# A change to a kernel

A Trainium2 kernel in raw Bass. Each change is traced through the code before it is run; then its result is given, and at the end why.

## The inputs

From the reference program:

~~~python
kernel_name = 'mk_gnn_resnorm_d4_gnn_r32_e98fc3'
~~~

The reference program's inputs, by name, type and shape:

~~~text
x: float32 [50000, 128]
src: int32 [25000]
dst: int32 [25000]
edge_weight: float32 [25000]
L0_gnn_Wm: float32 [257, 128]
L0_gnn_bm: float32 [128]
L0_gnn_W1: float32 [256, 128]
L0_gnn_b1: float32 [128]
L0_gnn_W2: float32 [128, 128]
L0_gnn_b2: float32 [128]
L1_gnn_W_src: float32 [3, 128, 128]
L1_gnn_W_dst: float32 [3, 128, 128]
L1_gnn_att: float32 [3, 128]
L1_gnn_bias: float32 [3, 128]
L2_gnn_weight: float32 [128, 256]
L2_gnn_bias: float32 [128]
L3_gnn_W1: float32 [128, 128]
L3_gnn_as1: float32 [4, 32]
L3_gnn_ad1: float32 [4, 32]
L3_gnn_b1: float32 [128]
L3_gnn_W2: float32 [128, 128]
L3_gnn_as2: float32 [4, 32]
L3_gnn_ad2: float32 [4, 32]
L3_gnn_b2: float32 [128]
L3_gnn_W3: float32 [128, 512]
L3_gnn_as3: float32 [4, 128]
L3_gnn_ad3: float32 [4, 128]
L3_gnn_b3: float32 [128]
~~~

## The kernel

This version passes the check below. Parts that the changes do not touch are left out, as marked.

~~~python
import concourse.bass as bass
from concourse import mybir
from contextlib import ExitStack
F32 = mybir.dt.float32
I32 = mybir.dt.int32
U8 = mybir.dt.uint8
BF16 = mybir.dt.bfloat16
ALU = mybir.AluOpType
ACT = mybir.ActivationFunctionType
P = 128
N, E = 50000, 25000
CH = 512
TILES = CH // P
DL, EL = 4, 5
NCH = -(-N // (CH * DL)) * DL
ECH = -(-E // (CH * EL)) * EL
NP, EP = NCH * CH, ECH * CH
DIT, EIT = NCH // DL, ECH // EL
NT = EP // P
RP = NT // 2
TAB = NP + EP
# ... lines 22 to 27 left out
CREDIT = 2 * EL
ENGINES = 5
STOP = 99
DEBUG = ()
class Stage:
    def __init__(self, sem):
        self.sem = sem
# ... lines 35 to 46 stand in the diff
        def sb(name, shape, dt=F32):
            return ctx.enter_context(nc.sbuf_tensor(name, shape, dt))
        def sem(name):
            return ctx.enter_context(nc.semaphore(name))
        def dram(name, shape, dt=F32):
            kind = "ExternalOutput" if name in dbg else "Internal"
            return nc.dram_tensor(name, shape, dt, kind=kind).ap()
        node_row = dram("node_row", [NP, 1], I32)
        table = [None] + [dram(f"table{i}", [TAB, P]) for i in range(1, 8)]
# ... lines 56 to 58 left out
        work = sb("work", [P, EP + 4 * EL * CH])
# ... lines 60 to 66 left out
        def rows(buf):
            return buf.rearrange("p (j f) -> p j f", j=TILES)
# ... lines 69 to 87 left out
        mats = {nm: sb(nm, [P, P]) for nm in
                "Wd0 Ws0 W1a W1b W2 Wz gS0 gS1 gS2 gD0 gD1 gD2 gB0 gB1 gB2 Wa Wx V1 V2 q0 q1 q2 q3 V3m".split()}
        c = {nm: sb("c_" + nm, [P, 1]) for nm in "bm b1 bz gb0 gb1 gb2 att0 att1 att2 natt0 natt1 natt2 vb1 vb2".split()}
        bc = {"gb2": sb("bc_gb2", [P, P])}
        bias3 = {nm: sb("bias_" + nm, [PARTS * 32, P], BF16) for nm in "b2 l2 b3".split()}
        ones3 = sb("ones3", [PARTS * 32, P], BF16)
        ww = sb("ww", [1, P])
        asd = {k: sb(f"asd{k}", [P, 2 * HEADS]) for k in (1, 2, 3)}
        src8 = {k: sb(f"src8{k}", [P, 2 * HEADS]) for k in (1, 2, 3)}
        dst8 = {k: sb(f"dst8{k}", [P, 2 * HEADS]) for k in (1, 2, 3)}
        block_mask = sb("block_mask", [P, HEADS])
        st = sb("st", [P, EL, TILES, 6])
        mv = sb("mv", [P, EL, TILES, 2])
        sd = sb("sd", [P, EL, TILES])
# ... lines 102 to 107 stand in the diff
        frow = sb("frow", [1, 2 * NT])
        erow = sb("erow", [1, 2 * NT + 2])
        ccol = sb("ccol", [RP, 4])
        def tmp(i):
            return work[0:RP, EP + i * 2 * P:EP + (i + 1) * 2 * P]
        T = {nm: tmp(i) for i, nm in enumerate("e s d f b t m w c u di dm".split())}
        bank = [ctx.enter_context(nc.psum_tensor(f"bank{i}", [P, CH], F32)) for i in range(8)]
        def stages(text):
            return {nm: Stage(sem(nm)) for nm in text.split()}
        all_stages = []
        def stage_set(prefix, text):
# ... lines 119 to 131 stand in the diff
        GA = stage_set("g_", "idx pre a self b la lb e row stored")
        LA = stage_set("l_", "idx gT a e row stored")
        CA = stage_set("c_", "g h t v relu r rows state")
        CM = stage_set("m_", "idx g t v c stored")
        C3 = stage_set("h_", "g h sum t v carry z")
        TL = stage_set("t_", "o y xt x r g state idx")
        s_spread = sem("spread")
# ... lines 139 to 146 left out
        def lane_sems(name, lanes):
            return [sem(f"{name}{l}") for l in range(lanes)]
        s_z = lane_sems("z_loaded", DL)
        s_zo = lane_sems("dense_store", DL)
        s_in = lane_sems("load", EL)
# ... lines 152 to 158 left out
        s_sync = sem("sync_step")
        s_zg, s_zs = sem("x_gathered"), sem("x_stored")
        s_settle, s_cz = sem("vector_step"), sem("carry_cleared")
        s_st = lane_sems("store", EL)
        block = ctx.enter_context(nc.Block())
        def at(it, lane):
# ... lines 165 to 167 left out
        def num(use, it, lane):
            return use * ECH + it * EL + lane
        def turn(use, it, per=1):
# ... lines 171 to 174 left out
        def end_phase(eng, last=False):
            phase_no[eng.engine] = phase_no.get(eng.engine, 0) + 1
            eng.drain().then_inc(s_phase, 1)
            if not last:
                eng.wait_ge(s_phase, ENGINES * phase_no[eng.engine])
                eng.nop()
        def settle(eng, s):
            eng.sem_inc(s, 1)
# ... lines 183 to 186 left out
        def rows4(src, mat, dst):
            for j in range(TILES):
                ins = nc.tensor.matmul(dst[:, j * P:(j + 1) * P], src[:, j * P:(j + 1) * P], mat[:, :],
                                       start=True, stop=True)
            return ins
        def bias_rows(nm, dst):
            four = bias3[nm][:, :].unsqueeze(1).to_broadcast([PARTS * 32, TILES, P])
            nc.tensor.matmul(dst.rearrange("p (j f) -> p j f", j=TILES), ones3[:, :], four, start=True, stop=False)
        def rows4_add(src, mat, dst, stop):
            for j in range(TILES):
                ins = nc.tensor.matmul(dst[:, j * P:(j + 1) * P], src[:, j * P:(j + 1) * P], mat[:, :],
                                       start=False, stop=stop and j == TILES - 1)
            return ins
# ... lines 200 to 230 left out
        for nm, v in (("b2", a["L0_gnn_b2"]), ("l2", a["L2_gnn_bias"]), ("b3", a["L3_gnn_b3"])):
# ... lines 232 to 241 left out
        def setup_sync(sp):
            for dst, src in col_loads:
                sp.dma_start(dst, src).then_inc(s_const, 16)
            with nc.allow_non_contiguous_dma(reason="1024 elements of the last layer's attention vectors"):
                for dst, src in loads:
                    sp.dma_start(dst, src).then_inc(s_w, 16)
            with sp.Fori(0, 5) as it:
                for l in range(2):
                    sp.wait_ge(s_mask, mask_stage.done(it * 2 + l) - 2)
# ... lines 251 to 254 left out
        def chain(eng, s):
            n = [0]
            def link(ins):
                n[0] += 1
                ins.then_inc(s, 1)
                eng.wait_ge(s, n[0])
            return link
        def setup_vector(dve):
            v = nc.vector
            link = chain(dve, s_dve)
            dve.sem_inc(s_mask, CREDIT)
            for stage in all_stages:
                dve.sem_inc(stage.sem, CREDIT)
            for l in range(EL):
                dve.sem_inc(s_st[l], 16)
            for nm in ("t0", "f0", "y0", "stored"):
                dve.sem_inc(D[nm].sem, D[nm].per_round)
# ... lines 272 to 318 left out
            link(v.tensor_tensor(mats["V3m"][:, :], mats["q0"][:, :], mats["q1"][:, :], ALU.add))
            link(v.tensor_tensor(mats["V3m"][:, :], mats["V3m"][:, :], mats["q2"][:, :], ALU.add))
            link(v.tensor_tensor(mats["V3m"][:, :], mats["V3m"][:, :], mats["q3"][:, :], ALU.add))
# ... lines 322 to 326 left out
            link(v.tensor_copy(mats["Wx"][:, :], turned[:, P:2 * P]))
            v.tensor_copy(tcol[:, 0:1], tcol[:, 1:2]).then_inc(s_set, 1)
            dve.wait_ge(s_setp, 2)
            b3 = bank[3]
# ... lines 331 to 345 left out
        def setup_tensor(pe):
# ... lines 347 to 355 left out
            b3 = bank[3]
# ... lines 357 to 371 left out
        def setup_pool(pool):
# ... lines 373 to 377 left out
            g.iota(slot_row, pattern=[[P, NT]], base=NP, channel_multiplier=1).then_inc(s_seta, 1)
            g.iota(node_iota, pattern=[[1, NP // P]], base=0, channel_multiplier=NP // P).then_inc(s_seta, 1)
# ... lines 380 to 383 left out
        def map_pool(pool):
# ... lines 385 to 417 left out
            for i, (cols, target) in enumerate(((src_col, staged), (dst_col, own[0]))):
                with pool.Fori(0, EIT) as it:
# ... lines 420 to 423 left out
                    settle(pool, s_dsc)
                    for l in range(EL):
                        for j in range(TILES):
                            pool.indirect_dma_start(rows(B[l])[:, j, :], None, a["x"],
                                                    bass.IndirectOffsetOnAxis(ap=idx[l][:, j:j + 1], axis=0))\
                                .then_inc(s_zg, 16)
                    pool.wait_ge(s_zg, it * (16 * EL * TILES) + 16 * EL * TILES * (1 + i * EIT))
                    settle(pool, s_dsc)
                    for l in range(EL):
                        pool.dma_start(slot_rows(target, at(it, l)), rows(B[l])).then_inc(s_zs, 16)
                    pool.wait_ge(s_zs, it * (16 * EL) + 16 * EL * (1 + i * EIT))
# ... lines 435 to 563 stand in the diff
                last.then_inc(LN["out"].sem, 1)
        def over_rows(vec):
# ... lines 566 to 601 stand in the diff
                for f, lag in free:
                    pool.wait_ge(f.sem, f.done(n - lag))
                    settle(pool, s_dsc)
                nc.gpsimd.tensor_copy(IDX[par][l][:, :], cols[:, bass.ds(it * (EL * TILES) + l * TILES, TILES)])\
                  .then_inc(stage.sem, 1)
                pool.wait_ge(stage.sem, stage.done(n))
                settle(pool, s_dsc)
                for j in range(TILES):
                    pool.indirect_dma_start(rows((into or GG)[par][l])[:, j, :], None, source,
# ... lines 611 to 613 left out
        def gathered(eng, phase, k, i2, par, l):
            before = sum(dmas("gathered", *p) for p in FULL_ORDER[:FULL_ORDER.index((phase, k))])
            eng.wait_ge(s_gather[par][l], i2 * (16 * TILES) + (16 * before * (EIT // 2) + 16 * TILES))
        def wait_chunk(eng, stage, n):
            eng.wait_ge(stage.sem, stage.done(n))
        def spread_mask(e0):
            return same[:, bass.ds(e0 + 1, CH)]
        def put_state(dve, src, it, l, signal):
            e0 = at(it, l)
            nc.vector.scalar_tensor_tensor(state[:, bass.ds(e0, CH)], spread_mask(e0), 0.0, src,
                                           ALU.is_equal, ALU.mult).then_inc(signal.sem, 1)
# ... lines 625 to 639 left out
        def dmas(what, phase, k):
            return {"store": {"first": 2, "scores2": 2, "scores4": 2, "combine": 1, "mean": 2},
                    "load": {"first": 1, "combine": 1, "heads": 1},
                    "load_own": {"first": 1, "combine": 2 if k == 2 else 1, "mean": 1, "heads": 2},
                    "gathered": {"scores2": TILES, "mean": TILES, "scores4": TILES}}[what].get(phase, 0)
        def landed(what, phase, k, it):
            before = sum(dmas(what, *p) for p in FULL_ORDER[:FULL_ORDER.index((phase, k))])
            per = dmas(what, phase, k)
            return it * (16 * per) + 16 * (before * EIT + per + (what == "store"))
        def rows_free(sp, phase, k, it, l):
            sp.wait_ge(s_st[l], landed("store", phase, k, it) - 16 * dmas("store", phase, k))
            settle(sp, s_sync)
        def stores_landed(sp, phase, k):
            for l in range(EL):
                sp.wait_ge(s_st[l], landed("store", phase, k, EIT - 1))
        def tail_vector(dve, k, it, into, feat, out_rows=H, res=H, par=None):
            for l in range(EL):
# ... lines 657 to 668 stand in the diff
                nc.scalar.activation(to, bank[l][:, :], ACT.Copy).then_inc(TL["x"].sem, 1)
            for l in range(EL if k in MAT_USE else 0):
                wait_chunk(act, TL["r"], num(MAT_USE[k], it, l))
                nc.scalar.activation(rows_to[l], bank[l][:, :], ACT.Copy).then_inc(TL["g"].sem, 1)
        def tail_tensor(pe, k, it, feat):
            for l in range(EL):
                wait_chunk(pe, LNS["out"], num(k, it, l))
                transpose4(H[l], bank[l]).then_inc(TL["xt"].sem, 1)
            for l in range(EL if k in MAT_USE else 0):
                wait_chunk(pe, TL["x"], num(k, it, l))
                rows4(feat[l], mats[TAILS[k]["mat"]], bank[l]).then_inc(TL["r"].sem, 1)
        def tail_sync(sp, k, it, rows_from):
            tl = TAILS[k]
            for l in range(EL):
                wait_chunk(sp, LNS["out"], num(k, it, l))
                settle(sp, s_sync)
                target, base = tl["keep"]
                sp.dma_start(slot_rows(target, at(it, l), base), rows(H[l])).then_inc(s_st[l], 16)
            for l in range(EL if k in MAT_USE else 0):
                wait_chunk(sp, TL["g"], num(MAT_USE[k], it, l))
                settle(sp, s_sync)
                sp.dma_start(slot_rows(tl["to"], at(it, l), NP), rows(rows_from[l])).then_inc(s_st[l], 16)
# ... lines 691 to 693 left out
        def first_sync(sp, use):
            with sp.Fori(0, EIT) as it:
                for l in range(EL):
                    rows_free(sp, "first", 0, it, l)
                    sp.dma_start(rows(G[l]), slot_rows(staged, at(it, l))).then_inc(s_in[l], 16)
                    sp.dma_start(rows(H[l]), slot_rows(own[0], at(it, l))).then_inc(s_in2[l], 16)
# ... lines 700 to 705 left out
        def first_tensor(pe, use):
            t = nc.tensor
            with pe.Fori(0, EIT) as it:
                for l in range(EL):
                    pe.wait_ge(s_in[l], landed("load", "first", 0, it))
                    wait_chunk(pe, TL["g"], num(0, it, l) - EL)
                    transpose4(G[l], bank[l]).then_inc(E0["gT"].sem, 1)
                for l in range(EL):
                    pe.wait_ge(s_in2[l], landed("load_own", "first", 0, it))
# ... lines 715 to 727 left out
                for l in range(EL):
                    wait_chunk(pe, E0["r"], num(0, it, l))
                    bias_rows("b2", bank[l])
                    rows4_add(A[l], mats["W2"], bank[l], True).then_inc(TL["o"].sem, 1)
                tail_tensor(pe, 0, it, A)
        def first_scalar(act, use):
            with act.Fori(0, EIT) as it:
                for l in range(EL):
                    wait_chunk(act, E0["gT"], num(0, it, l))
                    wait_chunk(act, TL["state"], num(0, it, l) - EL)
                    nc.scalar.activation(A[l], bank[l][:, :], ACT.Copy).then_inc(E0["a"].sem, 1)
# ... lines 739 to 742 left out
                for l in range(EL):
                    wait_chunk(act, E0["h"], num(0, it, l))
                    nc.scalar.activation(A[l], bank[l][:, :], ACT.Relu, bias=c["bz"][:, :]).then_inc(E0["r"].sem, 1)
# ... lines 746 to 774 left out
        def spread_done(eng, use):
            eng.wait_ge(s_spread, 2 * EIT * (use + 1))
        def scores2_sync(sp, k):
            with sp.Fori(0, EIT // 2) as i2:
                for par in range(2):
                    it = i2 * 2 + par
                    for l in range(EL):
                        gathered(sp, "scores2", k, i2, par, l)
                        settle(sp, s_sync)
                        sp.dma_start(slot_rows(staged, at(it, l)), rows(GG[par][l])).then_inc(s_st[l], 16)
                    for l in range(EL):
                        wait_chunk(sp, GA["row"], num(k, it, l))
                        settle(sp, s_sync)
                        sp.dma_start(scores[0:1, bass.ds(at(it, l), CH)], score_rows[l][0:1, :]).then_inc(s_st[l], 16)
                    for l in range(EL):
                        sp.wait_ge(s_st[l], landed("store", "scores2", k, it))
                        sp.sem_inc(GA["stored"].sem, 1)
# ... lines 792 to 819 left out
        def scores2_scalar(act, k):
            with act.Fori(0, EIT // 2) as i2:
                for par in range(2):
                    it = i2 * 2 + par
                    for l in range(EL):
                        wait_chunk(act, GA["pre"], num(k, it, l))
                        nc.scalar.activation(A[l], bank[l][:, :], ACT.Copy).then_inc(GA["a"].sem, 1)
                    for l in range(EL):
                        wait_chunk(act, GA["self"], num(k, it, l))
                        nc.scalar.activation(B[l], bank[l][:, :], ACT.Copy).then_inc(GA["b"].sem, 1)
                    for l in range(EL):
                        wait_chunk(act, GA["stored"], num(k, it, l) - EL)
                        wait_chunk(act, GA["e"], num(k, it, l))
                        nc.scalar.activation(score_rows[l][0:1, :], bank[l][0:1, :], ACT.Copy).then_inc(GA["row"].sem, 1)
        def scores2_vector(dve, k):
            spread_runs(dve, k)
            with dve.Fori(0, EIT) as it:
                for ready, buf, signal in (("a", A, "la"), ("b", B, "lb")):
                    for l in range(EL):
                        wait_chunk(dve, GA[ready], num(k, it, l))
# ... lines 840 to 855 left out
                        sp.sem_inc(LA["stored"].sem, 1)
# ... lines 857 to 1012 left out
        def split(buf, heads):
            return rows(buf) if heads == 1 else buf.rearrange("p (j f) -> p j f", j=TILES * HEADS)
# ... lines 1015 to 1066 left out
        def combine_scalar(act, k):
            with act.Fori(0, EIT) as it:
                for l in range(EL):
# ... lines 1070 to 1072 left out
                    nc.scalar.activation(B[l], A[l], ACT.Relu, bias=c[STEPS[k]["bias"]][:, :]).then_inc(CA["relu"].sem, 1)
                if k == 2:
                    tail_scalar(act, 1, it, None, None)
                else:
                    for l in range(EL):
                        wait_chunk(act, CA["r"], num(STEP_USE[k], it, l))
                        nc.scalar.activation(H[l], bank[l][:, :], ACT.Copy).then_inc(CA["rows"].sem, 1)
        def combine_tensor(pe, k):
            with pe.Fori(0, EIT) as it:
                for l in range(EL):
                    wait_chunk(pe, CA["g"], num(k, it, l))
                    wait_chunk(pe, CA["h"], num(k, it, l))
                    if k == 2:
                        wait_chunk(pe, TL["x"], num(1, it, l) - EL)
                    else:
                        wait_chunk(pe, CA["rows"], num(STEP_USE[k], it, l) - EL)
# ... lines 1089 to 1093 left out
                for l in range(EL):
                    wait_chunk(pe, CA["relu"], num(k, it, l))
                    if k == 2:
                        transpose4(B[l], bank[l]).then_inc(TL["o"].sem, 1)
                    elif STEPS[k]["mat"]:
                        rows4(B[l], mats[STEPS[k]["mat"]], bank[l]).then_inc(CA["r"].sem, 1)
# ... lines 1100 to 1105 left out
        def mean_sync(sp, k):
            with sp.Fori(0, EIT // 2) as i2:
                for par in range(2):
                    it = i2 * 2 + par
                    for l in range(EL):
                        rows_free(sp, "mean", 0, it, l)
                        sp.sem_inc(CM["stored"].sem, 1)
                        sp.dma_start(rows(H[l]), slot_rows(TAILS[2]["res"], at(it, l), TAILS[2]["base"])).then_inc(s_in2[l], 16)
# ... lines 1114 to 1120 left out
        def mean_vector(dve, k):
# ... lines 1122 to 1125 left out
            with dve.Fori(0, EIT // 2) as i2:
                for par in range(2):
# ... lines 1128 to 1132 left out
                    for l in range(EL):
                        wait_chunk(dve, CM["v"], num(0, it, l) - 1)
                        wait_chunk(dve, CM["t"], num(0, it, l))
                        v.tensor_tensor_scan(A[l], same[:, bass.ds(at(it, l), CH)], bank[l][:, :],
                                             A[(l - 1) % EL][:, CH - 1:CH], ALU.mult, ALU.add).then_inc(CM["v"].sem, 1)
                    tail_vector(dve, 2, it, GS[par], B)
        def mean_scalar(act, k):
            with act.Fori(0, EIT // 2) as i2:
                for par in range(2):
                    it = i2 * 2 + par
                    for l in range(EL):
                        wait_chunk(act, TL["r"], num(1, it, l) - EL)
                        wait_chunk(act, TL["state"], num(1, it, l) - EL)
                        nc.scalar.activation(B[l], state[:, bass.ds(at(it, l), CH)], ACT.Copy).then_inc(CM["c"].sem, 1)
                    tail_scalar(act, 2, it, B, GS[par])
        def mean_tensor(pe, k):
            with pe.Fori(0, EIT // 2) as i2:
                for par in range(2):
                    it = i2 * 2 + par
                    for l in range(EL):
                        wait_chunk(pe, CM["g"], num(0, it, l))
                        wait_chunk(pe, TL["g"], num(1, it, l) - EL)
                        transpose4(GS[par][l], bank[l]).then_inc(CM["t"].sem, 1)
                    for l in range(EL):
# ... lines 1157 to 1160 left out
                        rows4_add(B[l], mats["Wx"], bank[l], True).then_inc(TL["o"].sem, 1)
# ... lines 1162 to 1166 left out
        def heads_sync(sp, k):
            with sp.Fori(0, EIT) as it:
                for l in range(EL):
# ... lines 1170 to 1172 left out
                    wait_chunk(sp, TL["y"], num(3, it, l) - EL)
                    settle(sp, s_sync)
                    sp.dma_start(rows(G[l]), slot_rows(staged, at(it, l))).then_inc(s_in[l], 16)
                    sp.dma_start(rows(H[l]), slot_rows(table[7], at(it, l), NP)).then_inc(s_in2[l], 16)
                    sp.dma_start(rows(RES[l]), slot_rows(TAILS[3]["res"], at(it, l))).then_inc(s_in2[l], 16)
        def heads_pool(pool, k):
            first_it = 0
            def products(it, h):
                for l in range(EL):
# ... lines 1182 to 1184 left out
                    wait_chunk(pool, C3["sum"], head_num(it, h, l) - 2 * EL)
# ... lines 1186 to 1188 left out
            def scatter(it, l):
# ... lines 1190 to 1192 left out
                nc.gpsimd.tensor_copy(idx[l][:, :], last_row[:, bass.ds(it * (EL * TILES) + l * TILES, TILES)])\
                  .then_inc(TL["idx"].sem, 1)
                pool.wait_ge(TL["idx"].sem, TL["idx"].done(it * EL + l))
                settle(pool, s_dsc)
                wait_chunk(pool, LNS["out"], num(3, it, l))
# ... lines 1198 to 1217 left out
        def heads_vector(dve, k):
# ... lines 1219 to 1222 left out
            def body(it, others_before):
                for h in range(HEADS):
                    for l in range(EL):
                        n = head_num(it, h, l)
                        wait_chunk(dve, C3["g"], n)
                        wait_chunk(dve, C3["h"], n)
                        v.tensor_tensor(BH[h % 2][l], BH[h % 2][l], AH[h % 2][l], ALU.add).then_inc(C3["sum"].sem, 1)
                    for l in range(EL):
                        n = head_num(it, h, l)
                        wait_chunk(dve, C3["carry"], n - 1)
                        wait_chunk(dve, C3["z"], n - EL)
                        wait_chunk(dve, C3["t"], n)
                        v.tensor_tensor_scan(A[l], same[:, bass.ds(at(it, l), CH)], bank[l % 3][:, :],
                                             carry[:, h:h + 1], ALU.mult, ALU.add).then_inc(C3["v"].sem, 1)
                for l in range(EL):
                    wait_chunk(dve, C3["z"], head_num(it, HEADS - 1, l))
                    dve.wait_ge(s_in2[l], landed("load_own", "heads", 0, it))
                    wait_chunk(dve, LNS["out"], num(3, it, l) - EL)
                    v.tensor_tensor(SUM_ROWS[l], bank_out(3, l), RES[l], ALU.add).then_inc(TL["y"].sem, 1)
# ... lines 1242 to 1248 stand in the diff
                body(i + 1, True)
        def heads_scalar(act, k):
            with act.Fori(0, EIT) as it:
                def weigh(h):
                    for l in range(EL):
                        if h == 0:
                            act.wait_ge(s_in[l], landed("load", "heads", 0, it))
                        wait_chunk(act, C3["t"], head_num(it, h, l) - 2 * EL)
                        for j in range(TILES):
                            w = alpha[:, bass.ds(it * (EL * TILES * HEADS) + ((l * TILES + j) * HEADS + h), 1)]
                            ins = nc.scalar.activation(BH[h % 2][l][:, j * P:(j + 1) * P], G[l][:, j * P:(j + 1) * P],
                                                       ACT.Copy, scale=w)
                        ins.then_inc(C3["g"].sem, 1)
                weigh(0)
                for h in range(HEADS):
                    if h + 1 < HEADS:
                        weigh(h + 1)
                    for l in range(EL):
# ... lines 1267 to 1273 stand in the diff
                    for l in range(EL):
                        n = head_num(it, h, l)
                        wait_chunk(pe, C3["sum"], n)
                        wait_chunk(pe, C3["v"], n - 2)
                        transpose4(BH[h % 2][l], bank[l % 3]).then_inc(C3["t"].sem, 1)
                    for l in range(EL):
                        n = head_num(it, h, l)
                        wait_chunk(pe, C3["carry"], n)
                        if h == 0:
                            wait_chunk(pe, TL["y"], num(3, it, l) - EL)
                            bias_rows("b3", bank[3 + l])
                        rows4_add(A[l], mats[f"q{h}"], bank[3 + l], h == HEADS - 1).then_inc(C3["z"].sem, 1)
# ... lines 1286 to 1334 left out
        def _(pe):
# ... lines 1336 to 1339 left out
            run = dict(first=first_tensor, scores2=scores2_tensor,
                       scores4=scores4_tensor, weights=weights_tensor, combine=combine_tensor, mean=mean_tensor,
                       heads=heads_tensor)
            for i, (phase, k) in enumerate(ORDER):
                run[phase](pe, k)
                end_phase(pe, i == len(ORDER) - 1)
_WEIGHTS = ["L0_gnn_Wm", "L0_gnn_bm", "L0_gnn_W1", "L0_gnn_b1", "L0_gnn_W2", "L0_gnn_b2", "L1_gnn_W_src", "L1_gnn_W_dst",
            "L1_gnn_att", "L1_gnn_bias", "L2_gnn_weight", "L2_gnn_bias", "L3_gnn_W1", "L3_gnn_as1", "L3_gnn_ad1",
            "L3_gnn_b1", "L3_gnn_W2", "L3_gnn_as2", "L3_gnn_ad2", "L3_gnn_b2", "L3_gnn_W3", "L3_gnn_as3", "L3_gnn_ad3",
            "L3_gnn_b3"]
def kernel(**inputs):
    import numpy as _np
# ... lines 1352 to 1358 stand in the diff
    dst_all = _np.full(EP + 2, N, _np.int32)
    dst_all[0], dst_all[EP + 1] = -1, -1
    dst_all[1:E + 1] = inputs["dst"]
    ew = _np.zeros(EP, _np.float32)
    ew[:E] = inputs["edge_weight"]
    def by_tile(v):
        return _np.ascontiguousarray(v.reshape(NT, P).T)
    arrays = {"x": x, "src_col": by_tile(src), "dst_col": by_tile(dst_all[1:EP + 1]), "nxt_col": by_tile(dst_all[2:]),
              "dst_all": dst_all, "ew": ew}
    for name in _WEIGHTS:
        arrays[name] = _np.ascontiguousarray(inputs[name])
    args = {k: nc.dram_tensor("in_" + k, v.shape, mybir.dt.from_np(v.dtype), kind="ExternalInput").ap()
            for k, v in arrays.items()}
# ... lines 1372 to 1375 left out
~~~

## The check

Each version is built for the chip and then run in the instruction-level simulator with its race detector on. The run must end, and the outputs must be finite and agree with the reference within bounds. A version can fail by a data race, a semaphore race, a deadlock, NaN or inf, wrong values, a read of memory that it has not written, or a refusal by the build. The simulator fills memory that was never written with NaN and refuses most reads of bytes that still belong to an earlier tile.

## Change 1, to the kernel above

~~~diff
--- before.py
+++ after.py
@@ -35,12 +35,25 @@
     def done(self, n):
         return n + (CREDIT + 1)
 class Pass:
-    def __init__(self, sem, index, count):
-        self.sem, self.index, self.per_round = sem, index, count * DL
+    def __init__(self, sem, offsets, per_round):
+        self.sem, self.offsets, self.per_round = sem, offsets, per_round
     def done(self, it, lane):
-        return it * self.per_round + (self.per_round + self.index * DL + lane + 1)
+        return it * self.per_round + (self.per_round + self.offsets[lane])
     def done_before(self, it, lane):
-        return it * self.per_round + (self.index * DL + lane + 1)
+        return it * self.per_round + self.offsets[lane]
+EARLY, LATE = range(0, DL // 2), range(DL // 2, DL)
+GL = DL // 2
+DENSE_ORDER = [(EARLY, 1), (LATE, 4), (EARLY, 2), (LATE, 1), (EARLY, 3), (LATE, 2), (EARLY, 4), (LATE, 3)]
+def passes(sem, segments):
+    segments = [text.split() for text in segments.split("|")]
+    per_round = DL * sum(len(names) for names in segments)
+    offsets, count = {nm: {} for names in segments for nm in names}, 0
+    for lanes, segment in DENSE_ORDER:
+        for nm in segments[segment - 1]:
+            for l in lanes:
+                count += 1
+                offsets[nm][l] = count + (per_round if (lanes, segment) == (LATE, 4) else 0)
+    return {nm: Pass(sem, at, per_round) for nm, at in offsets.items()}
 def build(nc, a, out, dbg):
     ctx = ExitStack()
     with ctx:
@@ -102,6 +115,7 @@
         rs = sb("rs", [P, EL, TILES])
         carry = sb("carry", [P, HEADS])
         eps = sb("eps", [P, 1])
+        root = sb("root", [P, 1])
         score_rows = [shared[0:2 * HEADS, l * CH:(l + 1) * CH] for l in range(EL)]
         names_r = "cont contb contz contbz pre suf end".split()
         R = {nm: sb("r_" + nm, [RP, 2 * P]) for nm in names_r}
@@ -119,13 +133,10 @@
             got = {nm: Stage(sem(prefix + nm)) for nm in text.split()}
             all_stages.extend(got.values())
             return got
-        D = {}
-        for owner, text in (("tensor", "t0 m0 r0 t1 r1 t2 r2 t3 r3 t4 r4 t5 r5 t6 r6 t7 t8 r7"),
-                            ("scalar", "f0 f1 f0b xs0 f1b xs1 f0c xs2 f1c f0d p5 f1d p6 f0e x7"),
-                            ("vector", "y0 ya y1 y2 y3"), ("rows", "stored")):
-            s_pass = sem("dense_" + owner)
-            for i, nm in enumerate(text.split()):
-                D[nm] = Pass(s_pass, i, len(text.split()))
+        D = {**passes(sem("dense_tensor"), "t0 m0 r0|t1 r1 m2 r2 m3 r3|t4 r4|t5 r5 m6 r6 m7 t8 r7"),
+             **passes(sem("dense_scalar"), "f0 f1|f0b xs0 f1b xs1 f0c xs2|f1c|f0d p5 f1d p6 f0e x7"),
+             **passes(sem("dense_vector"), "y0|ya y1|y2|y3")}
+        D["stored"] = Pass(sem("dense_rows"), {l: l + 1 for l in range(DL)}, DL)
         LND = stage_set("dn_", "st var sd rs out")
         LNS = stage_set("sn_", "st var sd rs out")
         E0 = stage_set("e_", "gT a hT s m neg scan h r")
@@ -435,129 +446,173 @@
                     settle(pool, s_dsc)
         def chunk_rows(tensor, it, lane):
             return tensor[bass.ds(it * (DL * CH) + lane * CH, CH), :].rearrange("(p j) f -> p (j f)", j=TILES)
-        def norm_or_stage(eng, ready, it, l):
+        def norm_no(it, lanes, norm):
+            at = DENSE_ORDER.index((lanes, norm + 1)) + (len(DENSE_ORDER) if (lanes, norm) == (LATE, 3) else 0)
+            return it * (len(DENSE_ORDER) * GL) + at * GL
+        def norm_or_stage(eng, ready, it, lanes, l):
             if isinstance(ready, int):
-                eng.wait_ge(LND["out"].sem, LND["out"].done(it * (4 * DL) + (ready * DL + l)))
+                eng.wait_ge(LND["out"].sem, LND["out"].done(norm_no(it, lanes, ready) + l - lanes[0]))
             else:
                 eng.wait_ge(ready.sem, ready.done(it, l))
+        def dense_rounds(eng, segment, skipped):
+            def skip(which):
+                for s, n in skipped[which]:
+                    eng.drain().then_inc(s, n * GL)
+            for lanes, number in DENSE_ORDER:
+                if (lanes, number) == (LATE, 4):
+                    skip(0)
+                else:
+                    segment(0, lanes, number)
+            with eng.Fori(0, DIT - 1) as i:
+                for lanes, number in DENSE_ORDER:
+                    segment(i if (lanes, number) == (LATE, 4) else i + 1, lanes, number)
+            skip(1)
+            segment(DIT - 1, LATE, 4)
         def dense_sync(sp):
-            def load(it):
-                for l in range(DL):
+            def load(it, lanes):
+                for l in lanes:
                     sp.dma_start(d["z"][l], chunk_rows(a["x"], it, l)).then_inc(s_z[l], 16)
-            def body(it, more):
-                if more:
-                    for l in range(DL):
+            def store(it, lanes, buf, ready, target):
+                for l in lanes:
+                    norm_or_stage(sp, ready, it, lanes, l)
+                    settle(sp, s_sync)
+                    sp.dma_start(chunk_rows(target, it, l), d[buf][l]).then_inc(s_zo[l], 16)
+            def segment(it, lanes, number):
+                if number == 1 and not isinstance(it, int):
+                    for l in lanes:
+                        sp.wait_ge(s_zo[l], it * (16 * 8))
+                        sp.sem_inc(D["stored"].sem, 1)
+                if number == 2:
+                    for l in lanes:
                         sp.wait_ge(D["y0"].sem, D["y0"].done(it, l))
                         settle(sp, s_sync)
                         sp.wait_ge(D["t0"].sem, D["t0"].done(it, l))
                         settle(sp, s_sync)
                         sp.dma_start(d["z"][l], chunk_rows(a["x"], it + 1, l)).then_inc(s_z[l], 16)
-                for buf, ready, target in (("xs0", D["xs0"], table[1]), ("xs1", D["xs1"], table[2]),
-                                           ("xs2", D["xs2"], table[3]), ("x4", 1, table[4]),
-                                           ("p5", D["p5"], table[5]), ("p6", D["p6"], table[6]),
-                                           ("x7", D["x7"], table[7]), ("xo", 3, out)):
-                    for l in range(DL):
-                        norm_or_stage(sp, ready, it, l)
-                        settle(sp, s_sync)
-                        sp.dma_start(chunk_rows(target, it, l), d[buf][l]).then_inc(s_zo[l], 16)
-                for l in range(DL):
-                    sp.wait_ge(s_zo[l], it * (16 * 8) + 16 * 8)
-                    sp.sem_inc(D["stored"].sem, 1)
-            load(0)
-            with sp.Fori(0, DIT - 1) as it:
-                body(it, True)
-            body(DIT - 1, False)
+                    store(it, lanes, "xs0", D["xs0"], table[1])
+                    store(it, lanes, "xs1", D["xs1"], table[2])
+                    store(it, lanes, "xs2", D["xs2"], table[3])
+                    store(it, lanes, "x4", 1, table[4])
+                if number == 4:
+                    store(it, lanes, "p5", D["p5"], table[5])
+                    store(it, lanes, "p6", D["p6"], table[6])
+                    store(it, lanes, "x7", D["x7"], table[7])
+                    store(it, lanes, "xo", 3, out)
+            load(0, EARLY)
+            load(0, LATE)
+            dense_rounds(sp, segment, [[], []])
+            for l in range(DL):
+                sp.wait_ge(s_zo[l], DIT * 16 * 8)
+                sp.wait_ge(s_z[l], (DIT + 1) * 16)
         def dense_tensor(pe):
-            def t(it, buf, ready, signal, first=False):
-                for l in range(DL):
-                    n = it * DL + l
+            def second(l):
+                return bank[DL + l]
+            def t(it, lanes, buf, ready, signal, also=None, first=False):
+                for l in lanes:
                     if first:
                         pe.wait_ge(s_z[l], it * 16 + 16)
-                        pe.wait_ge(D["y3"].sem, D["y3"].done_before(it, l))
+                        pe.wait_ge(D["x7"].sem, D["x7"].done_before(it, l))
                     else:
-                        norm_or_stage(pe, ready, it, l)
+                        norm_or_stage(pe, ready, it, lanes, l)
+                    if also:
+                        pe.wait_ge(also.sem, also.done(it, l))
                     transpose4(d[buf][l], bank[l]).then_inc(D[signal].sem, 1)
-            def r(it, buf, ready, mat, signal, bias=None):
-                for l in range(DL):
+            def r(it, lanes, buf, ready, mat, signal, also=None, bias=None, to=None):
+                for l in lanes:
                     pe.wait_ge(ready.sem, ready.done(it, l))
+                    if also:
+                        pe.wait_ge(also.sem, also.done(it, l))
+                    to_bank = to(l) if to else bank[l]
                     if bias:
-                        bias_rows(bias, bank[l])
-                        rows4_add(d[buf][l], mats[mat], bank[l], True).then_inc(D[signal].sem, 1)
-                        continue
-                    rows4(d[buf][l], mats[mat], bank[l]).then_inc(D[signal].sem, 1)
-            with pe.Fori(0, DIT) as it:
-                t(it, "z", None, "t0", first=True)
-                for l in range(DL):
-                    pe.wait_ge(D["f0"].sem, D["f0"].done(it, l))
-                    nc.tensor.matmul(bank[l][:, :], mats["W1a"][:, :], d["f0"][l], start=True, stop=True)\
-                      .then_inc(D["m0"].sem, 1)
-                r(it, "f1", D["f1"], "W2", "r0", "b2")
-                t(it, "x1", 0, "t1")
-                r(it, "f0", D["f0b"], "gS0", "r1")
-                t(it, "xs0", D["xs0"], "t2")
-                r(it, "f1", D["f1b"], "gS1", "r2")
-                t(it, "xs1", D["xs1"], "t3")
-                r(it, "f0", D["f0c"], "gS2", "r3")
-                t(it, "x4", 1, "t4")
-                r(it, "f1", D["f1c"], "Wx", "r4", "l2")
-                t(it, "x5", 2, "t5")
-                r(it, "f0", D["f0d"], "V1", "r5")
-                t(it, "p5", D["p5"], "t6")
-                r(it, "f1", D["f1d"], "V2", "r6")
-                t(it, "p6", D["p6"], "t7")
-                t(it, "f0", D["f0e"], "t8")
-                r(it, "f0", D["x7"], "V3m", "r7", "b3")
+                        bias_rows(bias, to_bank)
+                        rows4_add(d[buf][l], mats[mat], to_bank, True).then_inc(D[signal].sem, 1)
+                    else:
+                        rows4(d[buf][l], mats[mat], to_bank).then_inc(D[signal].sem, 1)
+            def m(it, lanes, buf, ready, mat, signal, to=second):
+                for l in lanes:
+                    pe.wait_ge(ready.sem, ready.done(it, l))
+                    nc.tensor.matmul(to(l)[:, :], mats[mat][:, :], d[buf][l], start=True, stop=True)\
+                      .then_inc(D[signal].sem, 1)
+            def segment(it, lanes, number):
+                if number == 1:
+                    t(it, lanes, "z", None, "t0", first=True)
+                    m(it, lanes, "f0", D["f0"], "W1a", "m0", to=lambda l: bank[l])
+                    r(it, lanes, "f1", D["f1"], "W2", "r0", bias="b2")
+                if number == 2:
+                    t(it, lanes, "x1", 0, "t1")
+                    r(it, lanes, "f0", D["f0b"], "gS0", "r1")
+                    m(it, lanes, "f0", D["f0b"], "gS0", "m2")
+                    r(it, lanes, "f1", D["f1b"], "gS1", "r2", also=D["xs0"])
+                    m(it, lanes, "f1", D["f1b"], "gS1", "m3")
+                    r(it, lanes, "f0", D["f0c"], "gS2", "r3", also=D["xs1"])
+                if number == 3:
+                    t(it, lanes, "x4", 1, "t4", also=D["xs2"])
+                    r(it, lanes, "f1", D["f1c"], "Wx", "r4", bias="l2")
+                if number == 4:
+                    t(it, lanes, "x5", 2, "t5")
+                    r(it, lanes, "f0", D["f0d"], "V1", "r5")
+                    m(it, lanes, "f0", D["f0d"], "V1", "m6")
+                    r(it, lanes, "f1", D["f1d"], "V2", "r6", also=D["p5"])
+                    m(it, lanes, "f1", D["f1d"], "V2", "m7")
+                    t(it, lanes, "f0", D["f0e"], "t8", also=D["p6"])
+                    r(it, lanes, "f0", D["f0e"], "V3m", "r7", bias="b3", to=second)
+            dense_rounds(pe, segment, [[(D["t0"].sem, 7)], [(D["t0"].sem, 3)]])
         def dense_scalar(act):
-            def f(it, ready, buf, signal, func=ACT.Copy, bias=None, stored=False):
-                for l in range(DL):
+            def f(it, lanes, ready, buf, signal, func=ACT.Copy, bias=None, stored=False, at=0):
+                for l in lanes:
                     act.wait_ge(ready.sem, ready.done(it, l))
                     if stored:
                         act.wait_ge(D["stored"].sem, D["stored"].done_before(it, l))
                     kw = {} if bias is None else {"bias": bias[:, :]}
-                    nc.scalar.activation(d[buf][l], bank[l][:, :], func, **kw).then_inc(D[signal].sem, 1)
-            with act.Fori(0, DIT) as it:
-                f(it, D["t0"], "f0", "f0")
-                f(it, D["m0"], "f1", "f1", ACT.Relu, c["b1"])
-                norm_scalar(act, LND, DL, it * (4 * DL))
-                f(it, D["t1"], "f0", "f0b")
-                f(it, D["r1"], "xs0", "xs0", stored=True)
-                f(it, D["t2"], "f1", "f1b", ACT.Relu, c["gb0"])
-                f(it, D["r2"], "xs1", "xs1")
-                f(it, D["t3"], "f0", "f0c", ACT.Relu, c["gb1"])
-                f(it, D["r3"], "xs2", "xs2")
-                norm_scalar(act, LND, DL, it * (4 * DL) + 1 * DL)
-                f(it, D["t4"], "f1", "f1c")
-                norm_scalar(act, LND, DL, it * (4 * DL) + 2 * DL)
-                f(it, D["t5"], "f0", "f0d")
-                f(it, D["r5"], "p5", "p5")
-                f(it, D["t6"], "f1", "f1d", ACT.Relu, c["vb1"])
-                f(it, D["r6"], "p6", "p6")
-                f(it, D["t7"], "f0", "f0e", ACT.Relu, c["vb2"])
-                f(it, D["t8"], "x7", "x7")
-                norm_scalar(act, LND, DL, it * (4 * DL) + 3 * DL)
+                    nc.scalar.activation(d[buf][l], bank[at + l][:, :], func, **kw).then_inc(D[signal].sem, 1)
+            def segment(it, lanes, number):
+                if number == 1:
+                    f(it, lanes, D["t0"], "f0", "f0")
+                    f(it, lanes, D["m0"], "f1", "f1", ACT.Relu, c["b1"])
+                if number == 2:
+                    f(it, lanes, D["t1"], "f0", "f0b")
+                    f(it, lanes, D["r1"], "xs0", "xs0", stored=True)
+                    f(it, lanes, D["m2"], "f1", "f1b", ACT.Relu, c["gb0"], at=DL)
+                    f(it, lanes, D["r2"], "xs1", "xs1")
+                    f(it, lanes, D["m3"], "f0", "f0c", ACT.Relu, c["gb1"], at=DL)
+                    f(it, lanes, D["r3"], "xs2", "xs2")
+                if number == 3:
+                    f(it, lanes, D["t4"], "f1", "f1c")
+                if number == 4:
+                    f(it, lanes, D["t5"], "f0", "f0d")
+                    f(it, lanes, D["r5"], "p5", "p5")
+                    f(it, lanes, D["m6"], "f1", "f1d", ACT.Relu, c["vb1"], at=DL)
+                    f(it, lanes, D["r6"], "p6", "p6")
+                    f(it, lanes, D["m7"], "f0", "f0e", ACT.Relu, c["vb2"], at=DL)
+                    f(it, lanes, D["t8"], "x7", "x7")
+                norm_scalar(act, LND, lanes, norm_no(it, lanes, number - 1))
+            sqrt_table()
+            dense_rounds(act, segment, [[(D["f0"].sem, 6), (LND["sd"].sem, 1)], [(D["f0"].sem, 2), (LND["sd"].sem, 1)]])
+        def sqrt_table():
+            nc.scalar.activation(root[:, :], eps[:, :], ACT.Sqrt)
         def norm_scalar(act, LN, lanes, n0):
-            for l in range(lanes):
-                act.wait_ge(LN["var"].sem, LN["var"].done(n0 + l))
+            for l in lanes:
+                act.wait_ge(LN["var"].sem, LN["var"].done(n0 + l - lanes[0]))
                 nc.scalar.activation(sd[:, l, :], mv[:, l, :, 1], ACT.Sqrt, bias=eps[:, :])\
                   .then_inc(LN["sd"].sem, 1)
         def norm_vector(dve, LN, lanes, n0, ready, ready_sem, src, dst):
             v = nc.vector
-            for l in range(lanes):
+            for l in lanes:
                 dve.wait_ge(ready_sem, ready(l))
                 for j in range(TILES):
                     last = v.bn_stats(st[:, l, j, :], src[l][:, j * P:(j + 1) * P])
                 last.then_inc(LN["st"].sem, 1)
-            for l in range(lanes):
-                dve.wait_ge(LN["st"].sem, LN["st"].done(n0 + l))
+            for l in lanes:
+                dve.wait_ge(LN["st"].sem, LN["st"].done(n0 + l - lanes[0]))
                 settle(dve, s_settle)
                 for j in range(TILES):
                     last = v.bn_aggr(mv[:, l, j, :], st[:, l, j, :])
                 last.then_inc(LN["var"].sem, 1)
-            for l in range(lanes):
-                dve.wait_ge(LN["sd"].sem, LN["sd"].done(n0 + l))
+            for l in lanes:
+                dve.wait_ge(LN["sd"].sem, LN["sd"].done(n0 + l - lanes[0]))
                 v.reciprocal(rs[:, l, :], sd[:, l, :]).then_inc(LN["rs"].sem, 1)
-            for l in range(lanes):
-                dve.wait_ge(LN["rs"].sem, LN["rs"].done(n0 + l))
+            for l in lanes:
+                dve.wait_ge(LN["rs"].sem, LN["rs"].done(n0 + l - lanes[0]))
                 for j in range(TILES):
                     last = v.tensor_scalar(dst[l][:, j * P:(j + 1) * P], src[l][:, j * P:(j + 1) * P],
                                            mv[:, l, j, 0:1], rs[:, l, j:j + 1], ALU.subtract, ALU.mult)
@@ -566,36 +621,43 @@
             return vec[:, :].unsqueeze(1).to_broadcast([P, TILES, P])
         def dense_vector(dve):
             v = nc.vector
-            def plus(it, out_, in0, vec, ready, signal):
-                for l in range(DL):
-                    dve.wait_ge(ready.sem, ready.done(it, l))
-                    v.tensor_tensor(rows(d[out_][l]), rows(d[in0][l]), over_rows(bc[vec]), ALU.add)\
-                     .then_inc(D[signal].sem, 1)
-            def residual(it, ready, other, also, signal):
-                for l in range(DL):
+            def norm(it, lanes, number, signal, dst):
+                norm_vector(dve, LND, lanes, norm_no(it, lanes, number), lambda l: D[signal].done(it, l), D[signal].sem,
+                            d["y"], d[dst])
+            def residual(it, lanes, ready, other, also, signal, at=0):
+                for l in lanes:
                     dve.wait_ge(ready.sem, ready.done(it, l))
                     if also is None:
                         dve.wait_ge(s_z[l], it * 16 + 16)
-                        dve.wait_ge(LND["out"].sem, LND["out"].done(it * (4 * DL) + (l - DL)))
+                        dve.wait_ge(LND["out"].sem, LND["out"].done(norm_no(it, lanes, 3) - len(DENSE_ORDER) * GL + l - lanes[0]))
                     else:
-                        norm_or_stage(dve, also, it, l)
-                    v.tensor_tensor(d["y"][l], bank[l][:, :], d[other][l], ALU.add).then_inc(D[signal].sem, 1)
-            with dve.Fori(0, DIT) as it:
-                residual(it, D["r0"], "z", None, "y0")
-                norm_vector(dve, LND, DL, it * (4 * DL) + 0 * DL, lambda l: D["y0"].done(it, l), D["y0"].sem, d["y"], d["x1"])
-                plus(it, "y", "xs2", "gb2", D["xs2"], "ya")
-                for l in range(DL):
-                    dve.wait_ge(D["ya"].sem, D["ya"].done(it, l))
-                    v.scalar_tensor_tensor(d["y"][l], d["y"][l], 0.0, d["x1"][l], ALU.max, ALU.add)\
-                     .then_inc(D["y1"].sem, 1)
-                for l in range(DL):
-                    dve.wait_ge(D["stored"].sem, D["stored"].done_before(it, l))
-                    settle(dve, s_settle)
-                norm_vector(dve, LND, DL, it * (4 * DL) + 1 * DL, lambda l: D["y1"].done(it, l), D["y1"].sem, d["y"], d["x4"])
-                residual(it, D["r4"], "x4", 1, "y2")
-                norm_vector(dve, LND, DL, it * (4 * DL) + 2 * DL, lambda l: D["y2"].done(it, l), D["y2"].sem, d["y"], d["x5"])
-                residual(it, D["r7"], "x5", 2, "y3")
-                norm_vector(dve, LND, DL, it * (4 * DL) + 3 * DL, lambda l: D["y3"].done(it, l), D["y3"].sem, d["y"], d["xo"])
+                        norm_or_stage(dve, also, it, lanes, l)
+                    v.tensor_tensor(d["y"][l], bank[at + l][:, :], d[other][l], ALU.add).then_inc(D[signal].sem, 1)
+            def segment(it, lanes, number):
+                if number == 1:
+                    residual(it, lanes, D["r0"], "z", None, "y0")
+                    norm(it, lanes, 0, "y0", "x1")
+                if number == 2:
+                    for l in lanes:
+                        dve.wait_ge(D["xs2"].sem, D["xs2"].done(it, l))
+                        v.tensor_tensor(rows(d["y"][l]), rows(d["xs2"][l]), over_rows(bc["gb2"]), ALU.add)\
+                         .then_inc(D["ya"].sem, 1)
+                    for l in lanes:
+                        dve.wait_ge(D["ya"].sem, D["ya"].done(it, l))
+                        v.scalar_tensor_tensor(d["y"][l], d["y"][l], 0.0, d["x1"][l], ALU.max, ALU.add)\
+                         .then_inc(D["y1"].sem, 1)
+                    for l in lanes:
+                        dve.wait_ge(D["stored"].sem, D["stored"].done_before(it, l))
+                        settle(dve, s_settle)
+                    norm(it, lanes, 1, "y1", "x4")
+                if number == 3:
+                    residual(it, lanes, D["r4"], "x4", 1, "y2")
+                    norm(it, lanes, 2, "y2", "x5")
+                if number == 4:
+                    residual(it, lanes, D["r7"], "x5", 2, "y3", at=DL)
+                    norm(it, lanes, 3, "y3", "xo")
+            skipped = [(D["y0"].sem, 1)] + [(LND[nm].sem, 1) for nm in ("st", "var", "rs", "out")]
+            dense_rounds(dve, segment, [skipped, skipped])
         def gather4(pool, stage, cols, use, it, i2, par, source, free, into=None):
             for l in range(EL):
                 n = num(use, it, l)
@@ -657,12 +719,12 @@
                 wait_chunk(dve, TL["o"], num(k, it, l))
                 dve.wait_ge(s_in2[l], landed("load_own", *TAIL_PHASE[k], it))
                 nc.vector.tensor_tensor(into[l], bank_out(k, l), res[l], ALU.add).then_inc(TL["y"].sem, 1)
-            norm_vector(dve, LNS, EL, it * EL + k * ECH, lambda l: TL["y"].done(num(k, it, l)), TL["y"].sem, into, out_rows)
+            norm_vector(dve, LNS, range(EL), it * EL + k * ECH, lambda l: TL["y"].done(num(k, it, l)), TL["y"].sem, into, out_rows)
             for l in range(EL if k in MAT_USE else 0):
                 wait_chunk(dve, TL["x"], num(k, it, l))
                 put_state(dve, feat[l], it, l, TL["state"])
         def tail_scalar(act, k, it, feat, rows_to):
-            norm_scalar(act, LNS, EL, it * EL + k * ECH)
+            norm_scalar(act, LNS, range(EL), it * EL + k * ECH)
             for l in range(EL if k < 3 else 0):
                 wait_chunk(act, TL["xt"], num(k, it, l))
                 to = feat[l] if feat else state[:, bass.ds(at(it, l), CH)]
@@ -1242,7 +1304,7 @@
                 for l in range(EL if others_before else 0):
                     dve.wait_ge(s_out[l], it * (16 * TILES))
                     settle(dve, s_settle)
-                norm_vector(dve, LNS, EL, it * EL + 3 * ECH, lambda l: TL["y"].done(num(3, it, l)), TL["y"].sem,
+                norm_vector(dve, LNS, range(EL), it * EL + 3 * ECH, lambda l: TL["y"].done(num(3, it, l)), TL["y"].sem,
                             SUM_ROWS, OUT_ROWS)
             body(0, False)
             with dve.Fori(0, EIT - 1) as i:
@@ -1267,7 +1329,7 @@
                         wait_chunk(act, C3["v"], head_num(it, h, l))
                         nc.scalar.activation(carry[:, h:h + 1], A[l][:, CH - 1:CH], ACT.Copy)\
                           .then_inc(C3["carry"].sem, 1)
-                norm_scalar(act, LNS, EL, it * EL + 3 * ECH)
+                norm_scalar(act, LNS, range(EL), it * EL + 3 * ECH)
         def heads_tensor(pe, k):
             with pe.Fori(0, EIT) as it:
                 for h in range(HEADS):
@@ -1352,7 +1414,7 @@
     import concourse.bacc as _bacc
     from concourse.bass_utils import run_bass_kernel_spmd as _run
     nc = _bacc.Bacc("TRN2", target_bir_lowering=False, num_devices=1)
-    x = _np.zeros((NP, P), _np.float32)
+    x = _np.zeros((NP + DL * CH, P), _np.float32)
     x[:N] = inputs["x"]
     src = _np.zeros(EP, _np.int32)
     src[:E] = inputs["src"]
~~~

### Trace

1. The diff in order.
- `Pass` takes per-lane offsets. `EARLY`, `LATE`, `GL`, `DENSE_ORDER` and `passes` are new.
- `root` is a new [P,1] SBUF tile.
- `D` is rebuilt: t2, t3, t6 and t7 go, m2, m3, m6 and m7 come.
- `norm_no` and `norm_or_stage` number the LND semaphores by segment; `dense_rounds` runs the segments in `DENSE_ORDER`.
- `dense_sync`, `dense_tensor`, `dense_scalar` and `dense_vector` become segments over two lane pairs. Banks 4-7 are used through `second(l)`.
- `sqrt_table` is new, and the norm helpers take lane ranges.
- Three norm call sites (tail_vector, tail_scalar, heads) pass `range(EL)`.
- `x` gains `DL * CH` rows.

2. Constants: CH*DL = 2048, so NCH = 100, DIT = 25, NP = 51200. `DENSE_ORDER` indices: E1=0, L4=1, E2=2, L1=3, E3=4, L2=5, E4=6, L3=7. Round r runs L4 of iteration r-1, and round 0 leaves it out. The loop takes i = 0..23 with iterations 1..24; afterwards L4 of 24 runs alone. Every lane therefore still goes 1,2,3,4 in each iteration.

3. Do the offsets match emission? `passes` counts name by name, lane inside.
- Tensor emits t0 m0 r0; t1 r1 m2 r2 m3 r3; t4 r4; t5 r5 m6 r6 m7 t8 r7: 18 names, 72 per round.
- Scalar emits f0 f1; f0b xs0 f1b xs1 f0c xs2; f1c; f0d p5 f1d p6 f0e x7: 15 names, 60 per round.
- Vector emits y0; ya y1; y2; y3: 16 per round.

Each text agrees with its code. `dve.sem_inc(D[nm].sem, D[nm].per_round)` supplies the starting credit.

4. Do the skipped counts fit? Round 0 lacks L4: tensor 7, scalar 6, vector 1, and one norm, each times GL=2. The lists give exactly 7; 6 and sd 1; y0 1 and st/var/rs/out 1. After the loop the next L4 is preceded only by E1: tensor 3, scalar 2 and sd 1, vector 1 and the norms. These match. Last tensor value: `done(24,3)` of r7 = 24*72+72+(6+14+72) = 1892; the semaphore reaches 72+25*72+6+14 = 1892. Each skip increment sits on a `drain`, behind earlier work of its own engine, and each semaphore has a single owner.

5. `norm_no(it, LATE, 3)` = it*16+18, otherwise it*16 + 2*index. Every segment has one norm of two increments, so the count holds. y0 at it=0: EARLY asks 12-16+l+11 = 7..8, at most the credit 10. LATE asks 18-16+11 = 13..14; E1 gives 12 and the skip 14. Met.

6. Are early waits of LATE reachable? `D["x7"].done_before(0, 3)` = 4+12+60 = 76. ACT has 60+4+12 = 76 after its skip, which depends on E1 only. EARLY's value is at most 60.

7. Does `bank[l]` stay safe? In segment 1, t0 follows x7 of the previous iteration, now the last reader of `bank[l]`, since r7 writes `second(l)`. m0 waits f0, r0 waits f1, and t1 waits norm 0's out, which follows y0's read. r1 waits f0b; r2 has `also=D["xs0"]`; r3 has `also=D["xs1"]`; t4 has `also=D["xs2"]`; r4 waits f1c; t5 waits out 2, after y2. r5 waits f0d; r6 has `also=D["p5"]`; t8 has `also=D["p6"]`. No overwrite is left unordered.

8. `second(l)`: m2 writes, f1b reads; m3 waits f1b, f0c reads; m6 waits f0d, behind f0c on ACT; f1d reads; m7 waits f1d; f0e reads; r7 waits f0e; y3 reads. Can the next m2 overtake y3? m2 needs f0b, from t1, from out 0 of that iteration, and DVE reached that norm only after y0, which waits out of norm 3, after y3. That closes it by a chain. Different lanes have different banks, so no PSUM collision between engines arises.

9. The PSUM flags: `bias_rows(bias, to_bank)` starts the group, `rows4_add` adds into the same bank, and PE issues nothing else between them. The Trainium skill says a first matmul clears the bits of its whole bank; the other lanes lie elsewhere. `rows4` starts four times in one bank, yet nothing accumulates there.

10. Is the algebra kept? `rows4(f0, gS0)` gives x·gS0 by rows; m2 takes gS0 as stationary and f0 as moving, giving the transpose. It replaces the transpose of xs0. Moving width 512 fits one bank.

11. SBUF reuse on a lane. f0 is written by f0, f0b, f0c, f0d, f0e; each waits a PE instruction behind all earlier PE readers (t0 behind the previous r7, m3 behind m2, m7 behind m6). The Trainium skill says matmuls complete in program order. f1 is the same: m0 follows the previous m7, m2 follows r0, t4 follows m3, m6 follows r4. y is rewritten by ya only after xs2, which descends from out 0; y2 waits out 1, y3 out 2. st, mv, sd and rs are indexed by lane and guarded by the same outs.

12. Stores. Eight per lane and iteration: four in segment 2, four in segment 4. `sp.wait_ge(s_zo[l], it * (16 * 8))` at segment 1 comes when exactly those of earlier iterations are issued, so no partial count can pass. Credit 4, then increments in lane order 0,1,2,3; `done_before(1,0)` = 5 is the first. ACT waits it before xs0, and xs1, xs2, p5, p6, x7 come later on that queue; DVE waits it before x4 and xo.

13. Loads. z for it+1 follows y0 and t0 of it, both its readers. The last, it+1 = 25, reads rows 51200..53247, and `x` now has 53248. Per lane 26 loads, matching `(DIT + 1) * 16`. That also leaves no DMA in flight at the phase end.

14. Could the order deadlock? All engines walk the same segment order and wait only on earlier segments or on the same one. Inside segment 2, ACT reaches the norm after xs2, which DVE needs for ya; f1b needs only m2, which needs only f0b. Sync at E2 waits for out 1 of E2, and no engine needs a later sync step first. No cycle.

15. `sqrt_table` reads `eps` at the head of `dense_scalar`, earlier than the old first read. The write of `eps` and ACT's preamble are left out; a phase end between setup and dense would order it, but that is not printed. `root` is never read. The Sqrt call without bias relies on the default of the builder.

16. The helpers with `range(EL)` have `lanes[0]` = 0, so their numbers are unchanged. Drain increments of 14 are unusual, though `sem_inc` by CREDIT already uses more than one. The `d` layout is left out too; since each lane keeps its own order, an alias inside a lane is hardly disturbed.

17. Weighing: no printed line gives a fault. The riskiest new access is m2's write to `second(l)` against y3's read, closed by y0's wait on `norm_no(it, lanes, 3) - len(DENSE_ORDER) * GL`. What remains is the early `eps` read, the drain increments and unseen layout. The forecast is a pass.

Verdict before the run: it passes the check (chance of passing: 77 in 100).

### Result

The version passed the check.

## Why change 1 passed

A near version deadlocked:

~~~text
DeadlockException: Deadlock detected!
simulate(): machine quiescent with 52 timeline(s) still parked — deadlock:
  core 0 I-10746: parked on SemWait { wait: SyncWait { sync_type: semaphore, id: 100, ant_name: Some("dense_tensor"), wait_mode: sem_ge_imm, wait_value: Some(1891), wait_reg: None }, receive_overhead_ns: 11 }
  core 0 I-15228: parked on SemWait { wait: SyncWait { sync_type: semaphore, id: 101, ant_name: Some("dense_scalar"), wait_mode: sem_ge_imm, wait_value: Some(1565), wait_reg: None }, receive_overhead_ns: 29 }
[cut]
~~~

From that version to this one (the hunks that bear on the fault; one other is left out):

~~~diff
--- before.py
+++ after.py
@@ -456,8 +456,10 @@
                 eng.wait_ge(ready.sem, ready.done(it, l))
         def dense_rounds(eng, segment, skipped):
+            def skip(which):
+                for s, n in skipped[which]:
+                    eng.drain().then_inc(s, n * GL)
             for lanes, number in DENSE_ORDER:
                 if (lanes, number) == (LATE, 4):
-                    for s, n in skipped:
-                        eng.drain().then_inc(s, n)
+                    skip(0)
                 else:
                     segment(0, lanes, number)
@@ -465,4 +467,5 @@
                 for lanes, number in DENSE_ORDER:
                     segment(i if (lanes, number) == (LATE, 4) else i + 1, lanes, number)
+            skip(1)
             segment(DIT - 1, LATE, 4)
         def dense_sync(sp):
@@ -554,5 +557,5 @@
                     t(it, lanes, "f0", D["f0e"], "t8", also=D["p6"])
                     r(it, lanes, "f0", D["f0e"], "V3m", "r7", bias="b3", to=second)
-            dense_rounds(pe, segment, [(D["t0"].sem, 7 * GL)])
+            dense_rounds(pe, segment, [[(D["t0"].sem, 7)], [(D["t0"].sem, 3)]])
         def dense_scalar(act):
             def f(it, lanes, ready, buf, signal, func=ACT.Copy, bias=None, stored=False, at=0):
@@ -585,5 +588,5 @@
                 norm_scalar(act, LND, lanes, norm_no(it, lanes, number - 1))
             sqrt_table()
-            dense_rounds(act, segment, [(D["f0"].sem, 6 * GL), (LND["sd"].sem, GL)])
+            dense_rounds(act, segment, [[(D["f0"].sem, 6), (LND["sd"].sem, 1)], [(D["f0"].sem, 2), (LND["sd"].sem, 1)]])
         def sqrt_table():
             nc.scalar.activation(root[:, :], eps[:, :], ACT.Sqrt)
@@ -654,5 +657,6 @@
                     residual(it, lanes, D["r7"], "x5", 2, "y3", at=DL)
                     norm(it, lanes, 3, "y3", "xo")
-            dense_rounds(dve, segment, [(D["y0"].sem, GL)] + [(LND[nm].sem, GL) for nm in ("st", "var", "rs", "out")])
+            skipped = [(D["y0"].sem, 1)] + [(LND[nm].sem, 1) for nm in ("st", "var", "rs", "out")]
+            dense_rounds(dve, segment, [skipped, skipped])
         def gather4(pool, stage, cols, use, it, i2, par, source, free, into=None):
             for l in range(EL):
~~~

The riskiest place is the end of `dense_rounds`. `offsets` puts LATE segment 4 one round late, behind that round's EARLY segment 1: `count + (per_round if (lanes, segment) == (LATE, 4) else 0)`. After the loop `segment(DIT - 1, LATE, 4)` runs without that EARLY segment 1, so its increments must be supplied. `skip(1)` does this: 3 names on PE, 2 plus one `sd` on ACT, one each on DVE's five semaphores, all times `GL`.

The near version lacks `skip(1)`. There `dense_tensor` stands at 72 + 25*72 = 1872 after the loop. All 14 increments of the last segment bring at most 1886, while `r7` for lane 2 asks 24*72 + 72 + 72 + 6 + 13 = 1891, the first printed wait. `dense_scalar` stands at 60 + 25*60 = 1560; `f0d` for lane 2 asks 24*60 + 60 + 60 + 4 + 1 = 1565, the second. The message does not name the engines: likely DVE waits for `r7` and PE, at `r5`, for `f0d`. ACT in turn needs `t5` at 1879, and `t5` itself brings only 1874.

The deciding rule comes from the code: a wait's absolute count must be reached by the increments emitted. On a chip the near version's shortfall would also stall (not run).

The trace in hindsight. The forecast was right. Step 4 decided it: it checked both skip lists and recounted 1892 on both sides.

Step 3 is false in "16 per round": the vector text `y0|ya y1|y2|y3` has five names, 20 per round. The finding stands, since the credit and `done` both use the `per_round` that `passes` computes, and the offsets are counted from the same text. Step 1 says "Three norm call sites"; the diff changes four, two of them in heads.

Steps 15 and 16 left open the unseen write of `eps`, the drain increments and the layout of `d`. The pass settles them for the simulator only.

To carry over. When a loop is software-pipelined and waits use absolute counts, recount each semaphore for the prologue and for the segment after the loop, adding credit for every left-out segment that a later wait's count includes.
